# Transformer block: layer norm, multi-head attention and a router-weighted expert feed-forward

A Trainium2 kernel in raw Bass, and a series of changes to it. Each change is traced through the code, then its result is given.

The kernel first walks `NG` groups of 512 tokens through normalisation, the query, key and value projections and an expert feed-forward, with one program per compute engine laid out in slots by `run_slots`. Beside that phase, the tensor engine already computes score blocks whose row maxima the vector engine reduces out of PSUM. A loop over `BLOCKS` (head pair and key tile) then computes scores in `scores_bank`, exponentiates them into `p_sb` and accumulates the value products in `o_bank`, while the remaining maxima pass three per block through PSUM banks 5, 6 and 7. The sync engine streams query and key rows from DRAM into two-slot stacks such as `q_m` and `k_m`. Nothing orders the engines except explicit semaphores: `M` counts max-score matmuls, `R` counts reduced units, and `S`, `P` and `PV` count the attention steps.

## The inputs

The reference program's inputs, by name, type and shape:

~~~text
L0_attn_z: float32 [4, 1024, 128]
L0_attn_ln_w: float32 [128]
L0_attn_ln_b: float32 [128]
L0_attn_W_qkv: float32 [128, 384]
L0_attn_b_qkv: float32 [384]
L0_attn_W_proj: float32 [128, 128]
L0_attn_b_proj: float32 [128]
L0_ffn_W1: float32 [8, 128, 512]
L0_ffn_b1: float32 [8, 512]
L0_ffn_W2: float32 [8, 512, 128]
L0_ffn_b2: float32 [8, 128]
L0_ffn_Wr: float32 [128, 8]
L0_ffn_br: float32 [8]
~~~

## The kernel

This version passes the check below. Parts that the changes do not touch are left out, as marked.

~~~python
from contextlib import ExitStack
import concourse.bass as bass
from concourse import mybir
ALU = mybir.AluOpType
ACT = mybir.ActivationFunctionType
AX = mybir.AxisListType
F32 = mybir.dt.float32
F32R = mybir.dt.float32r
BF16 = mybir.dt.bfloat16
I32 = mybir.dt.int32
P = 128
TG = 512
TT = TG // P
PARTS = 3
SLOTS = 6
Q_PARTS = (0, 1, 2, 0, 1, 0)
K_PARTS = (0, 1, 0, 1, 0, 2)
HALF = 64
VC = 32
EPS = 1e-5
class Chain:
    def __init__(self, eng, sem):
# ... lines 23 to 28 left out
    def end(self):
        self.sync()
        self.eng.sem_inc(self.sem, -self.n)
        self.n = 0
def run_slots(slots, *plans):
    for s in slots:
        for plan, shift in plans:
            for step in plan.get(s + shift, []):
                step()
def attention_and_experts(nc, x, ln_w, ln_b, w_qkv, b_qkv, w_proj, b_proj, w1, b1, w2, b2, w_r, b_r, out):
    B, N, D = x.shape
    E, _, HID = w1.shape
    H = 16
    DH = D // H
    SCALE = float(DH) ** -0.5
    NG = B * N // TG
    HC = HID // P
    HT = E * HC
    KT = N // P
    NT = N // P
    RAW = 8
    RAW_V = 6
    LAG = 8
    PAIRS = B * H // 2
    PB = H // 2
    QROWS = DH * SLOTS
    SROWS = QROWS + PARTS
    VR = DH + 1
    PR = 4
    MXR = 3
    SC = HID // P - 1
    HS = E * SC
    HR = 4
    FR = 3
    WBR = 4
    assert D == P and N % TG == 0 and N // TG == 2 and HID % P == 0 and SROWS <= HALF
    x_g = x.rearrange("b (g t p) d -> (b g) p t d", p=P, t=TT)
    out_g = out.rearrange("b (g t p) d -> (b g) p t d", p=P, t=TT)
    q_dram = nc.dram_tensor("q_rows_dram", (B, D, SLOTS, N), BF16, kind="Internal").ap()
    k_dram = nc.dram_tensor("k_rows_dram", (B, D, SLOTS, N), BF16, kind="Internal").ap()
    w_dram = nc.dram_tensor("expert_w_dram", (NG, TT, E, P), F32, kind="Internal").ap()
    r_dram = nc.dram_tensor("rden_dram", (PAIRS, 2 * 2, TG), F32, kind="Internal").ap()
    m_dram = nc.dram_tensor("neg_max_dram", (PAIRS, 2, VC // NT, N), BF16, kind="Internal").ap()
    with ExitStack() as ctx:
        def sb(name, shape, dt=F32, c=ctx):
            return c.enter_context(nc.sbuf_tensor(name, shape, dt))
        def sem(name):
            return ctx.enter_context(nc.semaphore(name))
        xh = sb("xn_t_hi", [P, NG, TG], F32R)
        xl = sb("xn_t_lo", [P, NG, TG], F32R)
        ffn = sb("ffn_t", [P, NG, TG])
        v_sb = sb("v_sb", [P, B * KT, H, VR])
        q_s = sb("q_stack", [P, 2, N], BF16)
        k_s = sb("k_stack", [P, 2, N], BF16)
        q_m = sb("q_max_stack", [P, 2, N], BF16)
        k_m = sb("k_max_stack", [P, 2, 2, N], BF16)
        ident = sb("ident", [P, P])
        cols = sb("cols", [P, 64])
        mx = sb("neg_max_half", [P, MXR, 2, 2 * NT])
        nm = sb("neg_max_rest", [P, 2, 2, NT])
        nmp = sb("neg_max_parts", [P, 2, 2, VC // NT, NT], BF16)
        nmT = sb("neg_max_t", [P, 2, 2 * VC], BF16)
        ffn_ctx = ExitStack()
        fs = lambda name, shape, dt=F32: sb(name, shape, dt, ffn_ctx)
        w1h = fs("w1_hi", [P, E, HID], F32R)
        w1l = fs("w1_lo", [P, E, HID], F32R)
# ... lines 95 to 116 left out
        lg = fs("logits", [P, TT, E])
        top = fs("top8", [P, TT, 8])
        rt = fs("router", [P, 6, TT, E])
        rs = fs("router_sum", [P, 2, TT])
        wT = xnT[0:TT * E, 0:P]
        gt = qkf[:, 0, :]
        rows = acc[0:48, 0:P]
        ffn_ctx.close()
        w_raw = ffn
        v_raw = v_sb[:, KT:, :, :].rearrange("p t h r -> p (t h r)")
        att_ctx = ExitStack()
        ats = lambda name, shape, dt=F32: sb(name, shape, dt, att_ctx)
        p_sb = ats("p_ring", [P, PR, 2, 2, TG])
        wp_sb = ats("wp_sb", [P, D])
        o_sb = ats("o_sb", [P, 2, TG])
        heads = ats("heads_t", [P, NG, TG])
        rden_t = ats("rden_t", [P, 2, 2, TG])
        den = ats("den", [P, 2, 2 * 2 * TG // P])
        rden = ats("rden", [P, 2, 2 * 2 * TG // P])
        wp_last = ats("wp_last", [2 * DH, D])
        rden_last = ats("rden_last", [P, 2, 2, TT])
        msa = ats("msa", [P, 2, TT, 2 * DH])
        msaT = ats("msa_t", [2 * DH, 2, TG])
        y = ats("y", [P, NG, TG])
        x_out = ats("x_out", [P, NG, TT, D])
        att_ctx.close()
        psum = ctx.enter_context(nc.psum_tensor("psum", [P, 8 * TG], F32))
        bank = [psum[:, i * TG:(i + 1) * TG] for i in range(8)]
        b5, b6, b7 = bank[5], bank[4], bank[7]
        scores_bank = [psum[:, 2 * i * TG:(2 * i + 2) * TG] for i in range(2)]
        o_bank = bank[4]
        early_bank = [bank[6], bank[7]]
        MAXES = [(p, t, c) for p in range(PAIRS) for t in range(NT) for c in range(2)]
        EARLY_PAIRS = 9
        EARLY = EARLY_PAIRS * 4 * NT + 2 * NT
        BLOCKS = PAIRS * KT
        MAX_FROM = 2
        TRIO = 3
        ALL_SINGLES = [m + (hh,) for m in MAXES for hh in (1, 0)]
        SINGLES = ALL_SINGLES[EARLY:]
        def block_units(n):
            first = TRIO * (n - MAX_FROM)
            if first < 0:
                return (), ()
            at = [min(len(SINGLES), first + k) for k in (0, 2, 3)]
            return range(at[0], at[1]), range(at[1], at[2])
        def done_block(p):
            return MAX_FROM + (4 * NT * (p + 1) - EARLY - 1) // TRIO
        min_at = {done_block(p) + 1: p for p in range(EARLY_PAIRS, PAIRS)}
        turn_at = {done_block(p) + 3: p for p in range(EARLY_PAIRS, PAIRS)}
        def mx_at(u):
            p, t, c, hh = SINGLES[u]
            return ((p % MXR) * 2 + c) * 2 * NT + hh * NT + t
        def max_bank(u):
            if u % TRIO == TRIO - 1:
                return bank[7]
            beside = u + 1 if u % TRIO == 0 else u - 1
            return bank[6 if beside < len(SINGLES) and mx_at(u) > mx_at(beside) else 5]
        ENDS_FROM = BLOCKS - 2 * KT + 3
        EARLY_AT = [HT + 4 + (7 * m) // 10 for m in range(EARLY)]
        EARLY_DONE = [EARLY_AT[(p + 1) * 4 * NT - 1] for p in range(EARLY_PAIRS)]
        EARLY_MIN = [d + 2 for d in EARLY_DONE]
        EARLY_TURN = [d + 7 for d in EARLY_DONE]
        def maxes_of(p):
            return (p + 1) * 4 * NT
        C_B1, C_B2 = 0, HT
        C_LNW, C_LNB, C_BQ, C_BK, C_BP = (HT + E + i for i in range(5))
        NROW = HT + E + 5
        BESIDE = NG - NG // B
        def col(i):
            return cols[:, i:i + 1]
        sems = {}
        def S(name):
            if name not in sems:
                sems[name] = sem("s_" + name)
            return sems[name]
        s_wbc = [sem(f"s_wbc{e}") for e in range(E)]
        def wait(eng, name, it, per, k):
            if isinstance(it, int):
                if it * per + k > 0:
                    eng.wait_ge(S(name), it * per + k)
            else:
# ... lines 199 to 213 left out
        def project_bank(g):
            return bank[5 + 2 * (g % 2)]
        def y_bank(g):
            return bank[2 if g == NG - 1 else 6]
        def split(i):
            return i % HC < SC
        def nth(i):
            return (i // HC) * SC + min(i % HC, SC)
        def by_vector(i):
            return i % HC == 0
        def hl_done(eng, g, i):
            if i < 0:
                g, i = g - 1, i + HT
            if g < 0:
                return
            if by_vector(i):
                eng.wait_ge(S("hl_v"), g * E + i // HC + 1)
            else:
                eng.wait_ge(S("hl_p"), (g * E + i // HC) * (SC - 1) + i % HC)
        def gelu_done(eng, g, i):
            if i < 0:
                g, i = g - 1, i + HT
            if g < 0:
                return
            if split(i):
                eng.wait_ge(S("h32"), g * HS + nth(i) + 1)
            else:
                eng.wait_ge(S("hf"), g * E + i // HC + 1)
        def chunk(j):
            return (j // SC) * HC + j % SC
        block = ctx.enter_context(nc.Block())
        AHEAD = {13: 0, 14: 1, 17: 2, 22: 3}
        AHEAD_V = {15: 0, 16: 1, 20: 2, 22: 3}
        def prepare_first(pre, experts, extra=None, ahead=AHEAD):
            run_slots(range(HT), (pre(0), 0), (extra or {}, 0),
                      ({at: experts(0).get(k, []) for at, k in ahead.items()}, 0))
        def expert_phase(experts, pre, first=None, extra=None, foremost=None):
            full = range(HT)
            extra = extra or {}
            for g in range(NG):
                now = {k: steps for k, steps in experts(g).items() if g or k not in AHEAD.values()}
                plans = [(foremost or {}, g * HT)]
                plans.append((first or {}, 0) if g == 0 else (experts(g - 1), HT))
                plans.append((extra, g * HT))
                if g + 1 < NG:
                    plans.append((pre(g + 1), 0))
                plans.append((now, 0))
                run_slots(full, *plans)
            run_slots(range(LAG), (foremost or {}, NG * HT), (experts(NG - 1), HT), (extra, NG * HT))
        QP_ST = 6 * 16
        def sp_weight(sp, n):
            e, slot = n // 2, raw_slot(n)
            if slot < n:
                sp.wait_ge(S("w_lo"), slot + 1)
            dst = raw(n)
            if n % 2 == 0:
                sp.dma_start(dst, w1[e, :, :]).then_inc(S(f"w_raw{slot}"), 16)
            else:
                sp.dma_start(dst[:, 0:SC * D].rearrange("p (c d) -> p c d", c=SC),
                             w2[e, 0:SC * P, :].rearrange("(c p) d -> p c d", p=P)).then_inc(S(f"w_raw{slot}"), 16)
        def sp_load_x(sp, g):
            wait(sp, "t2", g, 1, 0)
            src = x_g[g] if isinstance(g, int) else x_g[bass.ds(g, 1)].rearrange("a p t d -> (a p) t d")
            sp.dma_start(xz[:, :, :], src).then_inc(S("x"), 16)
# ... lines 278 to 304 left out
        def sp_rows(sp, p, q_to, k_to, name):
            b, slot = p // PB, p % 2
            for hh in range(2):
                h = 2 * (p % PB) + hh
                rows = slice(HALF * hh, HALF * hh + QROWS)
                for t, to in ((q_dram, q_to[rows, slot, :]),
                              (k_dram, k_to[rows, slot, hh, :] if k_to is k_m else k_to[rows, slot, :])):
                    rows_of = t[b].rearrange("(h d) s t -> h (d s) t", d=DH)[h]
                    sp.dma_start(to, rows_of).then_inc(S(f"{name}{slot}"), 16)
# ... lines 314 to 322 left out
                sp.dma_start(q_s[HALF * hh + QROWS:HALF * hh + SROWS, slot, :], m_dram[p, hh, 0:PARTS, :])\
                    .then_inc(S(f"m_ld{slot}"), 16)
        def sp_heads(sp, p):
            b, slot = p // PB, p % 2
            sp.wait_ge(S("oe"), p + 1)
            for hh in range(2):
                h = 2 * (p % PB) + hh
                for a in range(2):
                    at = VC * (2 * hh + a)
                    sp.dma_start(heads[DH * h:DH * (h + 1), 2 * b + a, :], o_sb[at:at + DH, slot, :])\
                        .then_inc(S(f"o_st{slot}"), 16)
            n = TG // den.shape[2]
            sp.dma_start(den[:, slot, :], o_sb[DH:P:VC, slot, :].rearrange("a (n k) -> a n k", n=n))\
                .then_inc(S(f"den{slot}"), 16)
        def sp_rden_out(sp, p):
            slot = p % 2
            sp.wait_ge(S("rd"), p + 1)
            sp.dma_start(r_dram[p].rearrange("t (n k) -> (t n) k", k=den.shape[2]), rden[:, slot, :])\
                .then_inc(S(f"r_st{slot}"), 16)
        def sp_rden_in(sp, p):
            b, slot = p // PB, p % 2
            sp.wait_ge(S(f"r_st{slot}"), 16 * (p // 2 + 1))
            if b > 1:
                sp.wait_ge(S("hn"), 2 * (b - 1))
            for hh in range(2):
                h = 2 * (p % PB) + hh
                sp.dma_start(rden_t[DH * h:DH * (h + 1), b % 2, :, :].rearrange("r a t -> r (a t)"),
                             r_dram[p, 2 * hh:2 * hh + 2, :].rearrange("a t -> (a t)").partition_broadcast(DH))\
                    .then_inc(S(f"r_ld{b}"), 16)
        def sp_max_rows(sp, p):
            if p > 1:
                sp.wait_ge(S("M"), maxes_of(p - 2))
            sp_rows(sp, p, q_m, k_m, "mst")
        def sp_score_rows(sp, p):
            if p > 1:
                sp.wait_ge(S("S"), 2 * KT * (p - 1))
            sp_rows(sp, p, q_s, k_s, "st")
        @block.sync
        def _(sp):
            sp_load_x(sp, 0)
            for r0, r1, src in ((0, HT, b1.rearrange("e (c p) -> (e c) p", p=P)), (HT, HT + E, b2),
                                (C_LNW, C_LNW + 1, ln_w.rearrange("(a p) -> a p", a=1)),
                                (C_LNB, C_LNB + 1, ln_b.rearrange("(a p) -> a p", a=1)),
                                (C_BQ, C_BQ + 2, b_qkv[0:2 * D].rearrange("(a p) -> a p", p=P)),
                                (C_BP, C_BP + 1, b_proj.rearrange("(a p) -> a p", a=1))):
                sp.dma_start(rows[r0:r1, :], src).then_inc(S("rows"), 16)
            sp_weight(sp, 0)
            sp.dma_start(wr_sb[:, :], w_r).then_inc(S("wr"), 16)
            sp_weight(sp, 1)
            sp.dma_start(wqkv_sb[:, :], w_qkv).then_inc(S("wqkv"), 16)
            sp.dma_start(br_bc[:, :], b_r.partition_broadcast(P)).then_inc(S("br"), 16)
            for n in (2, 3):
                sp_weight(sp, n)
            sp.dma_start(bv_bc[:, :], b_qkv[2 * D:3 * D].partition_broadcast(P)).then_inc(S("bv"), 16)
            sp.dma_start(w2f[:, :, :], w2.rearrange("e (c p) d -> p e c d", p=P)[:, :, SC, :]).then_inc(S("w2f"), 16)
            for n in range(4, RAW + RAW_V):
                sp_weight(sp, n)
            sp_load_x(sp, 1)
            def spread_w(g, es=range(E)):
                for e in es:
                    sp_wbc(sp, g, e)
            for n in range(RAW + RAW_V, 2 * E):
                sp_weight(sp, n)
# ... lines 386 to 389 left out
            for g in range(1, NG):
# ... lines 391 to 405 left out
                for p in {2: [0], 3: [1], 4: [2, 3], 5: [4], 6: [5, 6], 7: [7]}.get(g, []):
                    sp_store_max(sp, p)
            sp_max_rows(sp, EARLY_PAIRS + 1)
            for p in range(2):
                sp_score_rows(sp, p)
                sp_load_max(sp, p)
            sp_store_max(sp, EARLY_PAIRS - 1)
            sp.wait_ge(S("m2"), NG * HT)
            sp.wait_ge(S("acc"), NG * (E - 1))
# ... lines 415 to 418 left out
            for n in range(BLOCKS):
                p, kt = divmod(n, KT)
                if kt == 1 and 1 <= p < PAIRS - 1:
                    sp_score_rows(sp, p + 1)
                if n in turn_at:
                    sp_store_max(sp, turn_at[n])
                if kt == 4 and 1 <= p < PAIRS - 1:
                    sp_load_max(sp, p + 1)
                for q in range(EARLY_PAIRS, PAIRS):
                    if n == done_block(q) and q + 2 < PAIRS:
                        sp_max_rows(sp, q + 2)
                if p > 0 and kt == 2:
                    sp_heads(sp, p - 1)
                if p > 0 and kt == (7 if p < PAIRS - 1 else 6):
                    sp_rden_out(sp, p - 1)
                if p > 1 and kt == 1:
                    sp_rden_in(sp, p - 2)
                if p == PAIRS - 1 and kt == 7:
                    sp_rden_in(sp, p - 1)
            for g in range(NG):
# ... lines 439 to 447 left out
        def _(pool):
# ... lines 449 to 455 left out
            def pre(g):
                def rest(w):
                    def step():
                        wait(pool, ("qf", "kf")[w], g, 1, 1)
                        pool.tensor_tensor(qkf[:, w, :], qkf[:, w, :], qkp[:, w, 0, :], ALU.subtract)\
                            .then_inc(S("r1"), 1)
                    return step
                def third(w):
                    def step():
                        wait(pool, "p1", g, 2, w + 1)
                        pool.tensor_tensor(qkp[:, w, 2, :], qkf[:, w, :], qkp[:, w, 1, :], ALU.subtract)\
                            .then_inc(S("qp"), 1)
                    return step
                return {4: [rsqrt(g, 1)], 8: [rsqrt(g, 2)], 21: [rest(0)], 22: [rest(1)],
                        25: [third(0)], 26: [third(1)]}
# ... lines 471 to 485 left out
                def step():
                    v, r, shift = nwt[:, 0, :], nwt[:, 1, :], nwt[:, 2, :]
                    if k == 1:
                        wait(pool, "mom", g, 1, 1)
                        ch.mark(pool.tensor_scalar(v, mv[:, :, 1], EPS, None, ALU.add))
                        ch.sync()
                        ch.mark(pool.tensor_tensor(r, v, nwt[:, 3, :], ALU.pow))
                        ch.sync()
                        ch.mark(pool.tensor_tensor(shift, mv[:, :, 0], r, ALU.mult))
                        ch.end()
                        pool.tensor_scalar(nwt[:, 5, :], shift, -1.0, None, ALU.mult).then_inc(S("nwt"), 1)
                    else:
                        ch.mark(pool.tensor_tensor(v, mv[:, :, 1], r, ALU.mult))
                        ch.sync()
                        ch.mark(pool.tensor_tensor(v, v, r, ALU.mult))
                        ch.sync()
                        ch.mark(pool.tensor_scalar(v, v, EPS, None, ALU.add))
                        ch.end()
                        pool.tensor_tensor(nwt[:, 4, :], v, nwt[:, 3, :], ALU.pow).then_inc(S("nwt"), 1)
                return step
            def experts(g):
                def add(e):
                    def step():
                        wait(pool, "stt", g, E, e + 1)
                        if e > 1:
                            wait(pool, "acc", g, E - 1, e - 1)
                        pool.tensor_tensor(acc[:, :], acc[:, :], prod[:, e % 2, :], ALU.add).then_inc(S("acc"), 1)
                    return step
                def low_h(i):
                    def step():
                        j = nth(i)
                        wait(pool, "h32", g, HS, j + 1)
                        before = chunk(j - HR) if j >= HR else chunk(j - HR + HS) - HT
                        wait(pool, "m2", g, HT, before + 1)
                        pool.tensor_tensor(hl[:, (g * HS + j) % HR, :], h32[:, (g * HS + j) % FR, :],
                                           hh[:, (g * HS + j) % HR, :].bitcast(F32), ALU.subtract)\
                            .then_inc(S("hl_p"), 1)
                    return step
                plan = {4 * e + 8: [add(e)] for e in range(1, E - 1)}
                for i in range(HT):
                    if split(i) and not by_vector(i):
                        plan.setdefault(i, []).append(low_h(i))
                return plan
# ... lines 529 to 536 left out
            def normalise_heads(b):
# ... lines 538 to 542 left out
                for a in range(2):
                    g = 2 * b + a
                    pool.tensor_tensor(heads[rows, g, :], heads[rows, g, :], rden_t[rows, b % 2, a, :], ALU.mult)\
                        .then_inc(S("hn"), 1)
            beside = {EARLY_MIN[p] + 1: [lambda p=p: neg_parts(p)] for p in range(EARLY_PAIRS)}
            for n in range(6):
                beside[4 * n + 3] = [lambda n=n: max_padding(n)]
            beside[30] = [value_ones]
            prepare_first(pre, experts, {11: [padding]})
# ... lines 552 to 554 left out
            pool.wait_ge(S("acc"), NG * (E - 1))
            for p in range(EARLY_PAIRS, PAIRS):
                g = p - EARLY_PAIRS
                if g < NG:
                    pool.tensor_tensor(y[:, g, :], xh[:, g, :].bitcast(F32), xl[:, g, :].bitcast(F32),
# ... lines 560 to 565 left out
        def _(act):
# ... lines 567 to 578 left out
            def pre(g):
# ... lines 580 to 592 left out
                def z_t():
                    if isinstance(g, int) and g == 0:
                        act.wait_ge(S("cols"), 1)
                    wait(act, "t2", g, 1, 1)
# ... lines 597 to 605 left out
                def qk(w):
                    def step():
                        wait(act, ("q", "k")[w], g, 1, 1)
                        wait(act, "qp", g, 2, w - 1)
                        if w == 0 and g > 1:
                            act.wait_ge(S("gated"), g - 1)
                        bk, bias = ((b5, C_BQ), (b6, C_BK))[w]
                        act.activation(qkf[:, w, :], bk[:, :], ACT.Identity, bias=col(bias))
                        wait(act, "qp_st", g, QP_ST, 0)
                        act.activation(qkp[:, w, 0, :], bk[:, :], ACT.Identity, bias=col(bias))\
                            .then_inc(S(("qf", "kf")[w]), 1)
# ... lines 617 to 627 left out
                    def step():
                        wait(act, "h", g, HT, i + 1)
                        up = bank[i % 2][:, :]
                        if not split(i):
                            wait(act, "m2", g, HT, i + 1 - 2 * HC)
                            act.activation(hf[:, (i // HC) % 2, :], up, ACT.Gelu, bias=col(C_B1 + i))\
                                .then_inc(S("hf"), 1)
                            return
                        j = nth(i)
                        before = chunk(j - HR) if j >= HR else chunk(j - HR + HS) - HT
                        wait(act, "m2", g, HT, before + 1)
                        act.activation(hh[:, (g * HS + j) % HR, :], up, ACT.Gelu, bias=col(C_B1 + i))\
                            .then_inc(S("hh"), 1)
                        hl_done(act, g, chunk(j - FR) if j >= FR else chunk(j - FR + HS) - HT)
                        act.activation(h32[:, (g * HS + j) % FR, :], up, ACT.Gelu, bias=col(C_B1 + i))\
                            .then_inc(S("h32"), 1)
# ... lines 644 to 652 left out
            def hi(ns):
                return [lambda n=n: weights_hi(n) for n in ns]
            pieces = {}
            for n in range(6, 2 * E):
                at = 1 + 2 * (n - 6)
                pieces[at] = [lambda n=n: weights_hi(n, 0)]
                pieces[at + 1] = [lambda n=n: weights_hi(n, 1)]
            prepare_first(pre, experts, {9: hi(range(2)), 12: hi(range(2, 4)), 24: hi(range(4, 6))})
            expert_phase(experts, pre, first=pieces)
            def o_copy(p):
                act.wait_ge(S("PV"), KT * (p + 1))
                if p > 1:
                    act.wait_ge(S(f"o_st{p % 2}"), 64 * (p // 2))
                    act.wait_ge(S(f"den{p % 2}"), 16 * (p // 2))
                act.activation(o_sb[:, p % 2, :], o_bank[:, :], ACT.Copy).then_inc(S("oe"), 1)
            for n in range(BLOCKS):
                p, kt = divmod(n, KT)
                for a in range(2):
                    s = 2 * n + a
                    if a == 0 and n >= PR:
                        act.wait_ge(S("PV"), n - PR + 1)
                    act.wait_ge(S("S"), s + 1)
                    act.activation(p_sb[:, n % PR, a, :, :].rearrange("p h t -> p (h t)"), scores_bank[s % 2],
                                   ACT.Exp, scale=SCALE).then_inc(S("P"), 1)
                if kt == 1 and p > 0:
                    o_copy(p - 1)
            o_copy(PAIRS - 1)
# ... lines 680 to 683 left out
        def _(pe):
# ... lines 685 to 727 left out
            def experts(g):
                def up(i):
                    def step():
                        if i == 0:
                            wait(pe, "xl", g, 1, 1)
                        if isinstance(g, int) and g == 0 and i % HC == 0:
                            n = 2 * (i // HC) + 2
                            pe.wait_ge(S("w_lo"), n)
                        gelu_done(pe, g, i - 2)
                        e, c = i // HC, i % HC
                        o = bank[i % 2][:, :]
                        ws = slice(c * P, (c + 1) * P)
                        pe.matmul(o, w1l[:, e, ws], G(xh, g), start=True, stop=False)
                        pe.matmul(o, w1h[:, e, ws], G(xh, g), start=False, stop=False)
                        pe.matmul(o, w1h[:, e, ws], G(xl, g), start=False, stop=True).then_inc(S("h"), 1)
                    return step
                def down(i):
                    def step():
                        e, c = i // HC, i % HC
                        if c == 0:
                            wait(pe, "stt", g, E, e - 1)
                        o = bank[2 + e % 2][:, :]
                        ws = slice(c * D, (c + 1) * D)
                        if not split(i):
                            wait(pe, "hf", g, E, e + 1)
                            if isinstance(g, int) and g == 0 and e == 0:
                                pe.wait_ge(S("w2f"), 16)
                            pe.matmul(o, w2f[:, e, :], hf[:, e % 2, :], start=False, stop=True).then_inc(S("m2"), 1)
                            return
                        j = nth(i)
                        at = (g * HS + j) % HR
                        wait(pe, "hh", g, HS, j + 1)
                        pe.matmul(o, w2l[:, e, ws], hh[:, at, :], start=(c == 0), stop=False)
                        pe.matmul(o, w2h[:, e, ws], hh[:, at, :], start=False, stop=False)
                        hl_done(pe, g, i)
                        pe.matmul(o, w2h[:, e, ws], hl[:, at, :], start=False, stop=False).then_inc(S("m2"), 1)
                    return step
                plan = {i: [up(i)] for i in range(HT)}
                for i in range(HT):
                    plan.setdefault(i + 3, []).append(down(i))
                return plan
            def early_scores(m):
                p, t, c, hh = ALL_SINGLES[m]
                if (t, c, hh) == (0, 0, 1):
                    pe.wait_ge(S(f"mst{p % 2}"), 64 * (p // 2 + 1))
                if m > 1:
                    pe.wait_ge(S("R"), m - 1)
                pe.matmul(early_bank[m % 2][:, :], q_m[:, p % 2, t * P:(t + 1) * P],
                          k_m[:, p % 2, hh, c * TG:(c + 1) * TG], start=True, stop=True).then_inc(S("M"), 1)
            def max_scores(u):
                p, t, c, hh = SINGLES[u]
                if (t, c, hh) == (0, 0, 1):
                    pe.wait_ge(S(f"mst{p % 2}"), 64 * (p // 2 + 1))
                if u == 0:
                    pe.wait_ge(S("R"), EARLY)
                    pe.wait_ge(S("vd"), NG)
                elif u >= TRIO and u % TRIO != 1:
                    pe.wait_ge(S("R"), EARLY + u - (1 if u % TRIO == 0 else 2))
                rows = slice(HALF * hh, HALF * hh + QROWS)
                pe.matmul(max_bank(u)[:, :], q_m[rows, p % 2, t * P:(t + 1) * P],
                          k_m[rows, p % 2, hh, c * TG:(c + 1) * TG], start=True, stop=True).then_inc(S("M"), 1)
            beside = {}
            for m in range(EARLY):
                beside.setdefault(EARLY_AT[m], []).append(lambda m=m: early_scores(m))
            prepare_first(pre, experts)
            expert_phase(experts, pre, extra=beside)
            def scores(s, singles):
                n, a = divmod(s, 2)
                p, kt = divmod(n, KT)
                slot = p % 2
                if s > 1:
                    pe.wait_ge(S("P"), s - 1)
                if (kt, a) == (0, 0):
                    pe.wait_ge(S(f"st{slot}"), 64 * (p // 2 + 1))
                    pe.wait_ge(S(f"m_ld{slot}"), 32 * (p // 2 + 1))
                for hh in range(2):
                    rows = slice(HALF * hh, HALF * hh + SROWS)
                    i = pe.matmul(scores_bank[s % 2][:, hh * TG:(hh + 1) * TG], k_s[rows, slot, kt * P:(kt + 1) * P],
                                  q_s[rows, slot, a * TG:(a + 1) * TG], start=True, stop=True)
                i.then_inc(S("S"), 1)
                for u in singles:
                    max_scores(u)
            def pv(n):
                p, kt = divmod(n, KT)
                b = p // PB
                pe.wait_ge(S("P"), 2 * n + 2)
                if n == 0:
                    pe.wait_ge(S("v_ones"), 1)
                if kt == 0:
                    if p > 0:
                        pe.wait_ge(S("oe"), p)
                    else:
                        pe.wait_ge(S("o_zero"), 1)
                for hh in range(2):
                    for a in range(2):
                        at = VC * (2 * hh + a)
                        i = pe.matmul(o_bank[at:at + VR, :], v_sb[:, b * KT + kt, 2 * (p % PB) + hh, :],
                                      p_sb[:, n % PR, a, hh, :], start=(kt == 0), stop=(kt == KT - 1),
                                      skip_group_check=True)
                i.then_inc(S("PV"), 1)
            def last_out():
                pe.wait_ge(S("oe"), PAIRS)
                for j in range(TT):
                    i = pe.transpose(o_bank[:, j * P:(j + 1) * P], o_sb[:, (PAIRS - 1) % 2, j * P:(j + 1) * P],
                                     ident[:, :])
                i.then_inc(S("ot"), 1)
            def last_turn(a):
                pe.wait_ge(S("od"), 1)
                pe.wait_ge(S("P"), 2 * BLOCKS)
                for j in range(TT):
                    m = pe.transpose(bank[a][0:2 * DH, j * P:(j + 1) * P], msa[:, a, j, :], ident[:, :])
                m.then_inc(S("tm"), 1)
            def project(g):
                if g == 0:
                    pe.wait_ge(S("wp"), 32)
                    pe.wait_ge(S("R"), EARLY + len(SINGLES))
                wait(pe, "hn", 0, 0, g + 1)
                wait(pe, "y", 0, 0, g - 1)
                rows = slice(0, D) if g < BESIDE else slice(0, D - 2 * DH)
                i = pe.matmul(project_bank(g)[:, :], wp_sb[rows, :], heads[rows, g, :], start=True, stop=g < BESIDE)
                if g < BESIDE:
                    i.then_inc(S("tp"), 1)
            def project_last(g):
                pe.wait_ge(S("tmc_a" if g == BESIDE else "tmc"), 1)
                pe.matmul(project_bank(g)[:, :], wp_last[:, :], msaT[:, g - BESIDE, :], start=False, stop=True)\
                    .then_inc(S("tp"), 1)
            def y_turn(g):
                wait(pe, "yg", 0, 0, g + 1)
                if g < NG - 1:
                    wait(pe, "ty", 0, 0, g)
                for t in range(TT):
                    m = pe.transpose(y_bank(g)[:, t * P:(t + 1) * P], y[:, g, t * P:(t + 1) * P], ident[:, :])
                m.then_inc(S("tt"), 1)
            ends = {}
            for g in range(BESIDE):
                ends.setdefault(4 * g, []).append(lambda g=g: project(g))
                ends.setdefault(4 * g + 2, []).append(lambda g=g: y_turn(g))
            pe.wait_ge(S("h32"), NG * HS)
            pe.wait_ge(S("hf"), NG * E)
            for n in range(BLOCKS):
                p, kt = divmod(n, KT)
                halves = block_units(n)
                at = 2 * (n - ENDS_FROM)
                scores(2 * n, halves[0])
                for step in ends.get(at, []):
                    step()
                if n == 0:
                    pe.wait_ge(S("stt"), NG * E)
                scores(2 * n + 1, halves[1])
                if n > 1:
                    pv(n - 2)
                for step in ends.get(at + 1, []):
                    step()
            pv(BLOCKS - 2)
            pv(BLOCKS - 1)
            for at in range(2 * (BLOCKS - ENDS_FROM), 4 * BESIDE + 1):
                for step in ends.get(at, []):
                    step()
            last_out()
            for g in range(BESIDE, NG):
                project(g)
            for a in range(2):
                last_turn(a)
            for step in (project_last, y_turn):
                for g in range(BESIDE, NG):
                    step(g)
        @block.vector
        def _(dve):
            ch = Chain(dve, S("dve_own"))
            def spread(t0, t1):
                def step():
                    for t in range(t0, t1):
                        i = dve.bn_stats(st1[:, t, :], xz[:, t, :])
                    ch.mark(i)
                return step
            def pre(g):
                def moments():
                    ch.sync()
                    wait(dve, "nwt", g, 2, 0)
                    for t in range(TT):
# ... lines 908 to 952 left out
                    def step():
                        wait(dve, "r1", g, 2, w + 1)
                        dve.tensor_copy(qkp[:, w, 1, :], qkf[:, w, :]).then_inc(S("p1"), 1)
# ... lines 956 to 970 left out
            def experts(g):
                def low_h(i):
                    def step():
                        j = nth(i)
                        wait(dve, "h32", g, HS, j + 1)
                        before = chunk(j - HR) if j >= HR else chunk(j - HR + HS) - HT
                        wait(dve, "m2", g, HT, before + 1)
                        dve.tensor_tensor(hl[:, (g * HS + j) % HR, :], h32[:, (g * HS + j) % FR, :],
                                          hh[:, (g * HS + j) % HR, :].bitcast(F32), ALU.subtract)\
                            .then_inc(S("hl_v"), 1)
                    return step
                def combine(e):
                    def step():
                        wait(dve, "m2", g, HT, (e + 1) * HC)
                        if isinstance(g, int):
                            dve.wait_ge(s_wbc[e], 16 * (g + 1))
                        else:
                            dve.wait_ge(s_wbc[e], 16 * g + 16)
                        if e == 0:
                            wait(dve, "acc", g, E - 1, 0)
                        if e > 2:
                            wait(dve, "acc", g, E - 1, e - 2)
                        dst = prod[:, e % 2, :] if e else acc[:, :]
                        dve.scalar_tensor_tensor(dst, bank[2 + e % 2][:, :], col(C_B2 + e), wbc[:, e % WBR, :],
                                                 ALU.add, ALU.mult).then_inc(S("stt"), 1)
# ... lines 996 to 1008 left out
                for i in range(HT):
                    if split(i) and by_vector(i):
                        plan.setdefault(i + 1, []).append(low_h(i))
                return plan
            def row_max(units):
                if not units:
                    return
                for u in units:
                    p, t, c, hh = SINGLES[u]
                    if (t, c, hh) == (0, 0, 1):
                        dve.wait_ge(S("mn"), p - MXR + 1)
                dve.wait_ge(S("M"), EARLY + units[-1] + 1)
                flat = mx[:, :, :, :].rearrange("p s c n -> p (s c n)")
                at = sorted(mx_at(u) for u in units)
                if len(at) == 2:
                    dve.tensor_reduce(flat[:, at[0]:at[1] + 1:at[1] - at[0]],
                                      psum[:, 5 * TG:7 * TG].rearrange("p (u t) -> p u t", u=2), AX.X, ALU.max,
                                      negate=True).then_inc(S("R"), 2)
                else:
                    dve.tensor_reduce(flat[:, at[0]:at[0] + 1], max_bank(units[0]), AX.X, ALU.max,
                                      negate=True).then_inc(S("R"), 1)
            def half_min(p):
                dve.wait_ge(S("R"), maxes_of(p))
                if p > 1:
                    dve.wait_ge(S("nmp"), p - 1)
                halves = [mx[:, p % MXR, c, :].rearrange("p (h t) -> p h t", h=2) for c in range(2)]
                dve.tensor_tensor(nm[:, p % 2, :, :], halves[0], halves[1], ALU.min).then_inc(S("mn"), 1)
            def max_turn(p):
                dve.wait_ge(S("nmp"), p + 1)
# ... lines 1038 to 1041 left out
            def early_max(m):
                def step():
                    p, t, c, hh = ALL_SINGLES[m]
                    if p >= MXR and (t, c, hh) == (0, 0, 1):
                        dve.wait_ge(S("mn"), p - MXR + 1)
                    dve.wait_ge(S("M"), m + 1)
                    dve.tensor_reduce(mx[:, p % MXR, c, hh * NT + t:hh * NT + t + 1], early_bank[m % 2], AX.X, ALU.max,
                                      negate=True).then_inc(S("R"), 1)
                return step
            def lo(ns):
                return [lambda n=n: weights_lo(dve, n) for n in ns]
            def o_zero():
                dve.wait_ge(S("vd"), NG)
                dve.memset(o_bank[:, :], 0.0).then_inc(S("o_zero"), 1)
            beside = {(NG - 1) * HT + 2: [o_zero]}
            passes = {}
            for m in range(EARLY):
                passes.setdefault(EARLY_AT[m], []).append(early_max(m))
            for p in range(EARLY_PAIRS):
                beside.setdefault(EARLY_MIN[p], []).append(lambda p=p: half_min(p))
                beside.setdefault(EARLY_TURN[p], []).append(lambda p=p: max_turn(p))
            prepare_first(pre, experts, {12: lo(range(2)), 14: lo([2]), 17: lo([3]), 27: lo([4]), 29: lo([5])}, AHEAD_V)
            expert_phase(experts, pre, first={2 * (n - 6) + 3: lo([n]) for n in range(6, 2 * E)}, extra=beside, foremost=passes)
# ... lines 1065 to 1103 left out
            for g in range(BESIDE):
                ends.setdefault(4 * g, []).append(lambda g=g: (sum_y(g), gate_y(g)))
                ends.setdefault(4 * g + 2, []).append(lambda g=g: finish(g))
            dve.wait_ge(S("vd"), NG)
            for n in range(BLOCKS):
                halves = block_units(n)
                p, kt = divmod(n, KT)
                at = 2 * (n - ENDS_FROM)
                if n in min_at:
                    half_min(min_at[n])
                row_max(halves[0])
                if n in turn_at:
                    max_turn(turn_at[n])
                if p > 0 and kt == (6 if p < PAIRS - 1 else 5):
                    head_rden(p - 1)
                for step in ends.get(at, []):
                    step()
                row_max(halves[1])
                for step in ends.get(at + 1, []):
                    step()
# ... lines 1124 to 1133 left out
_INS = ["L0_attn_z", "L0_attn_ln_w", "L0_attn_ln_b", "L0_attn_W_qkv", "L0_attn_b_qkv", "L0_attn_W_proj",
        "L0_attn_b_proj", "L0_ffn_W1", "L0_ffn_b1", "L0_ffn_W2", "L0_ffn_b2", "L0_ffn_Wr", "L0_ffn_br"]
def kernel(**inputs):
# ... lines 1137 to 1142 left out
    for name in _INS:
        a = _np.ascontiguousarray(inputs[name])
        arrays[f"in_{name}_dram"] = a
        args.append(nc.dram_tensor(f"in_{name}_dram", a.shape, _mybir.dt.from_np(a.dtype), kind="ExternalInput").ap())
    shape = inputs["L0_attn_z"].shape
    args.append(nc.dram_tensor("out_0_dram", shape, _mybir.dt.float32, kind="ExternalOutput").ap())
# ... lines 1149 to 1152 left out
~~~

## The check

Each version is built for the chip and then run in the instruction-level simulator with its race detector on. The run must end, and the outputs must be finite and agree with the reference within bounds. A version can fail by a data race (a PSUM bank conflict among them), a semaphore race, a deadlock, NaN or inf, wrong values, a read of memory that it has not written, or a refusal by the build. The simulator fills memory that was never written with NaN and refuses most reads of bytes that still belong to an earlier tile.

## Change 1, to the kernel above

~~~diff
--- before.py
+++ after.py
@@ -351,7 +351,7 @@
                     .then_inc(S(f"r_ld{b}"), 16)
         def sp_max_rows(sp, p):
             if p > 1:
-                sp.wait_ge(S("M"), maxes_of(p - 2))
+                sp.wait_ge(S("M"), maxes_of(p - 2) + (1 if p - 2 >= EARLY_PAIRS else 0))
             sp_rows(sp, p, q_m, k_m, "mst")
         def sp_score_rows(sp, p):
             if p > 1:
~~~

In `sp_max_rows`, the wait on `M` before the rows of pair `p` are loaded is raised by one where `p - 2 >= EARLY_PAIRS`. Two things are to be checked: whether `M` can reach `maxes_of(p - 2) + 1` without any matmul that depends on the load being held back, and whether that count implies that every read of `q_m` and `k_m` for pair `p - 2` has finished.

`EARLY` is 9 * 32 + 16 = 304, so pair 9 ends at unit 15 of `SINGLES`, where `M` is `maxes_of(9)` = 320. The 321st increment comes from unit 16, the first of pair 10. Its `mst0` wait is 64 * 6 = 384, filled by `sp_max_rows(sp, EARLY_PAIRS + 1)`, which stands before the block loop. For a later pair q the extra unit belongs to q + 1, whose rows the sync queue requested at `done_block(q - 1)`; `q + 2 < PAIRS` makes that unit exist. Where it has an `R` wait, that names earlier units only, and the score rows ahead of it were requested at `kt == 1` and `kt == 4` of the preceding pair. No matmul needed for the count depends on the load of q + 2.

`max_scores` adds one to `M` per matmul, and `for u in singles:` walks u upward. The Trainium skill's page "TensorE: Matmul & The Clock Gate" states that matmuls complete in program order. Count 320 therefore already covers every matmul of pair 9, each reading `q_m` and `k_m` together, and 321 covers them too.

Verdict: it passes the check.

Result: the version passed the check.

## Change 2, on top of change 1

This one passes the check and is taken as given; a later change starts from it.

~~~diff
--- before.py
+++ after.py
@@ -151,6 +151,7 @@
         EARLY = EARLY_PAIRS * 4 * NT + 2 * NT
         BLOCKS = PAIRS * KT
         MAX_FROM = 2
+        KT_COPY = 3
         TRIO = 3
         ALL_SINGLES = [m + (hh,) for m in MAXES for hh in (1, 0)]
         SINGLES = ALL_SINGLES[EARLY:]
@@ -164,6 +165,8 @@
             return MAX_FROM + (4 * NT * (p + 1) - EARLY - 1) // TRIO
         min_at = {done_block(p) + 1: p for p in range(EARLY_PAIRS, PAIRS)}
         turn_at = {done_block(p) + 3: p for p in range(EARLY_PAIRS, PAIRS)}
+        def issue_order(units):
+            return sorted(units, key=lambda u: (u % TRIO == TRIO - 1, -SINGLES[u][3]))
         def mx_at(u):
             p, t, c, hh = SINGLES[u]
             return ((p % MXR) * 2 + c) * 2 * NT + hh * NT + t
@@ -778,11 +781,12 @@
                 p, t, c, hh = SINGLES[u]
                 if (t, c, hh) == (0, 0, 1):
                     pe.wait_ge(S(f"mst{p % 2}"), 64 * (p // 2 + 1))
-                if u == 0:
+                leads = u % TRIO == TRIO - 1 or u == issue_order(range(u - u % TRIO, u - u % TRIO + 2))[0]
+                if u < TRIO and leads:
                     pe.wait_ge(S("R"), EARLY)
                     pe.wait_ge(S("vd"), NG)
-                elif u >= TRIO and u % TRIO != 1:
-                    pe.wait_ge(S("R"), EARLY + u - (1 if u % TRIO == 0 else 2))
+                elif u >= TRIO and leads:
+                    pe.wait_ge(S("R"), EARLY + u - u % TRIO - (0 if u % TRIO == TRIO - 1 else 1))
                 rows = slice(HALF * hh, HALF * hh + QROWS)
                 pe.matmul(max_bank(u)[:, :], q_m[rows, p % 2, t * P:(t + 1) * P],
                           k_m[rows, p % 2, hh, c * TG:(c + 1) * TG], start=True, stop=True).then_inc(S("M"), 1)
@@ -805,7 +809,7 @@
                     i = pe.matmul(scores_bank[s % 2][:, hh * TG:(hh + 1) * TG], k_s[rows, slot, kt * P:(kt + 1) * P],
                                   q_s[rows, slot, a * TG:(a + 1) * TG], start=True, stop=True)
                 i.then_inc(S("S"), 1)
-                for u in singles:
+                for u in issue_order(singles):
                     max_scores(u)
             def pv(n):
                 p, kt = divmod(n, KT)
@@ -868,12 +872,13 @@
                 p, kt = divmod(n, KT)
                 halves = block_units(n)
                 at = 2 * (n - ENDS_FROM)
-                scores(2 * n, halves[0])
+                ahead = n > KT and kt == KT_COPY
+                scores(2 * n, [*halves[0], *halves[1]] if ahead else halves[0])
                 for step in ends.get(at, []):
                     step()
                 if n == 0:
                     pe.wait_ge(S("stt"), NG * E)
-                scores(2 * n + 1, halves[1])
+                scores(2 * n + 1, () if ahead else halves[1])
                 if n > 1:
                     pv(n - 2)
                 for step in ends.get(at + 1, []):
~~~

## Change 3, on top of change 1

~~~diff
--- before.py
+++ after.py
@@ -151,6 +151,7 @@
         EARLY = EARLY_PAIRS * 4 * NT + 2 * NT
         BLOCKS = PAIRS * KT
         MAX_FROM = 2
+        KT_COPY = 3
         TRIO = 3
         ALL_SINGLES = [m + (hh,) for m in MAXES for hh in (1, 0)]
         SINGLES = ALL_SINGLES[EARLY:]
@@ -164,6 +165,8 @@
             return MAX_FROM + (4 * NT * (p + 1) - EARLY - 1) // TRIO
         min_at = {done_block(p) + 1: p for p in range(EARLY_PAIRS, PAIRS)}
         turn_at = {done_block(p) + 3: p for p in range(EARLY_PAIRS, PAIRS)}
+        def issue_order(units):
+            return sorted(units, key=lambda u: (u % TRIO == TRIO - 1, -SINGLES[u][3]))
         def mx_at(u):
             p, t, c, hh = SINGLES[u]
             return ((p % MXR) * 2 + c) * 2 * NT + hh * NT + t
@@ -868,7 +871,8 @@
                 p, kt = divmod(n, KT)
                 halves = block_units(n)
                 at = 2 * (n - ENDS_FROM)
-                scores(2 * n, halves[0])
+                ahead = n > KT and kt == KT_COPY
+                scores(2 * n, [*halves[0], *halves[1]] if ahead else halves[0])
                 for step in ends.get(at, []):
                     step()
                 if n == 0:
~~~

The change defines `KT_COPY` and `issue_order` and, in blocks where `ahead` holds, passes both halves to `scores(2 * n, ...)`, leaving the `scores(2 * n + 1, halves[1])` call as printed. Two things are to be checked: whether each unit is issued exactly once so that `M` matches the counts its waiters use, and whether `bank[7]` is not written again before `row_max` has read it.

`ahead` first holds at n = 11, where `kt` is 3 and n exceeds 8. There `block_units(11)` gives units 27 and 28 as `halves[0]` and unit 29 as `halves[1]`. `scores(22, ...)` now issues 27, 28 and 29, and `scores(2 * n + 1, halves[1])` issues 29 once more. `M` stands at 304 + 27 = 331 before the block, at 334 after the first copy of 29 and at 335 after the second, so units are not issued once each.

Unit 29 goes to `bank[7]`, since 29 % 3 is 2. `row_max(halves[1])` waits for `M` at 304 + 29 + 1 = 334, which the first copy supplies. The second copy waits for `R` at 304 + 29 - 2 = 331, which counts reads through unit 26 only; the read of unit 29 raises `R` from 333 to 334. The `P` wait in `scores` orders it behind the scalar engine alone. The vector engine can thus read bank 7 while the second copy writes it.

The surplus in `M` also makes block 12's `row_max` waits pass one matmul early, but block 11's read comes before them.

Verdict: it fails with a data race.

Result: the version failed with a data race.

~~~text
PsumBankConflict: PSUM bank conflict (core 0): DVE READ(psum) and the earlier PE WRITE(psum) both use PSUM bank 7, partitions 0-31, and nothing orders them: the earlier instruction is PE instruction #1980 and engine DVE is only synchronized with PE instructions through #1977. Two engines may not access one 2048-byte PSUM bank within the same 32-partition quadrant at the same time, reads included and whether or not their bytes overlap (here partitions 0-127 on PE and 0-127 on DVE): the bank is one single-ported RAM per partition and the hardware does not arbitrate. On trn2 the NEFF runs to completion and NRT reports TRAINIUM_NC_ERROR_TYPE_PSUM_COLLISION (NRT_EXEC_COMPLETED_WITH_ERR, code 1004), a colliding read can return corrupted data and a colliding Activation or DVE write is mostly dropped; measured for every pairing of a PE write, an Activation read or write and a DVE read or write in one block, clean across quadrants and across banks. Order the two with a semaphore wait, or put them on different banks. (neuron-cc's scheduler fences such pairs, in a pass concourse does not run; Tile serializes the accesses to each PSUM bank.)
[cut]
~~~

## Change 4, on top of change 2

~~~diff
--- before.py
+++ after.py
@@ -809,7 +809,7 @@
                     i = pe.matmul(scores_bank[s % 2][:, hh * TG:(hh + 1) * TG], k_s[rows, slot, kt * P:(kt + 1) * P],
                                   q_s[rows, slot, a * TG:(a + 1) * TG], start=True, stop=True)
                 i.then_inc(S("S"), 1)
-                for u in issue_order(singles):
+                for u in singles:
                     max_scores(u)
             def pv(n):
                 p, kt = divmod(n, KT)
~~~

The loop in `scores` now walks `singles` in the order given, while `max_scores` still derives `leads` from `issue_order`. Two things are to be checked: whether the unit issued first in each pair of units is the one that `leads` makes wait on `R`, and whether `bank[5]` and `bank[6]` have both been read by `row_max` before either is overwritten.

`EARLY` is even, so even units have hh = 1 and odd units hh = 0. `leads` picks the hh = 1 unit of the first two in a trio. In block 2 that is unit 0, which is also issued first. In block 3 the first two units are 3 (hh = 0) and 4 (hh = 1): `for u in singles:` issues 3 first, yet of these two `leads` is true only for 4. Unit 3 therefore passes both `R` branches without a wait.

`mx_at(0)` = 12 exceeds `mx_at(1)` = 4, so unit 0 sits in `bank[6]` and unit 1 in `bank[5]`; one `tensor_reduce` reads both and raises `R` from 304 to 306. `mx_at(3)` = 20 exceeds `mx_at(4)` = 13, so unit 3 overwrites `bank[6]` and unit 4 `bank[5]`. Unit 4 waits for 304 + 3 - 1 = 306, which protects bank 5. Before unit 3, the tensor engine has waited for `R` only up to `EARLY` = 304, by units 0 and 2.

Nothing holds unit 3's write behind that read of bank 6. The Trainium skill's page "PSUM — Partial Sum Buffer" states that the hardware does not arbitrate such an overlap.

Verdict: it fails with a data race.

Result: the version failed with a data race.

~~~text
PsumBankConflict: PSUM bank conflict (core 0): PE WRITE(psum) and the earlier DVE READ(psum) both use PSUM bank 6, partitions 0-31, and nothing orders them: the earlier instruction is DVE instruction #699 and engine PE is only synchronized with DVE instructions through #697. Two engines may not access one 2048-byte PSUM bank within the same 32-partition quadrant at the same time, reads included and whether or not their bytes overlap (here partitions 0-127 on DVE and 0-127 on PE): the bank is one single-ported RAM per partition and the hardware does not arbitrate. On trn2 the NEFF runs to completion and NRT reports TRAINIUM_NC_ERROR_TYPE_PSUM_COLLISION (NRT_EXEC_COMPLETED_WITH_ERR, code 1004), a colliding read can return corrupted data and a colliding Activation or DVE write is mostly dropped; measured for every pairing of a PE write, an Activation read or write and a DVE read or write in one block, clean across quadrants and across banks. Order the two with a semaphore wait, or put them on different banks. (neuron-cc's scheduler fences such pairs, in a pass concourse does not run; Tile serializes the accesses to each PSUM bank.)
[cut]
~~~
